# Field rows taken from the first pair-sum tile instead of a selector matmul of their own; row, square and layer-0 slots moved earlier and the PSUM use count reduced

A Trainium2 kernel in raw Bass, reviewed for correctness before it was run.

## The reference

~~~python
import numpy as np
import jax
import jax.numpy as jnp
def _softmax(x, axis=-1):
    return jax.nn.softmax(x, axis=axis)
def _gelu(x):
    return jax.nn.gelu(x, approximate=True)
def _silu(x):
    return jax.nn.silu(x)
def _sigmoid(x):
    return jax.nn.sigmoid(x)
def _layernorm(x, axis=-1, eps=1e-05):
    m = jnp.mean(x, axis=axis, keepdims=True)
    v = jnp.var(x, axis=axis, keepdims=True)
    return (x - m) / jnp.sqrt(v + eps)
def _scatter_add(tgt, idx, src, axis=0):
    return tgt.at[idx].add(src)
def _segment_sum(src, seg, n):
    return jax.ops.segment_sum(src, seg, n)
kernel_name = 'mk_dlrm_tower_d1_rec_r8_18cb6b'
def setup_inputs(seed: int=0):
    np.random.seed(seed)
    _w = jnp.asarray
    def _rec_inputs():
        import jax
        import jax.numpy as jnp
        _tk = jax.random.key(seed)
        dense_ctx = jax.random.normal(jax.random.fold_in(_tk, 190), (2048, 16), jnp.float32)
        ids = jnp.stack([jax.random.randint(jax.random.fold_in(_tk, 200 + f), (2048,), 0, v, jnp.int32) for f, v in enumerate([125000, 12500, 1000, 1000, 12500, 1250, 125000, 12500, 1000, 1250, 1250, 1000, 1250, 1250, 1250, 125000, 1000, 125000, 1250, 12500, 12500, 1000, 1000, 12500, 125000, 12500, 1250, 1250, 1000, 125000, 1000, 12500])], axis=1)
        tbl_0 = 0.05 * jax.random.normal(jax.random.fold_in(_tk, 500 + 0), (125000, 16), jnp.float32)
        tbl_1 = 0.05 * jax.random.normal(jax.random.fold_in(_tk, 500 + 1), (12500, 16), jnp.float32)
        tbl_2 = 0.05 * jax.random.normal(jax.random.fold_in(_tk, 500 + 2), (1000, 16), jnp.float32)
        tbl_3 = 0.05 * jax.random.normal(jax.random.fold_in(_tk, 500 + 3), (1000, 16), jnp.float32)
        tbl_4 = 0.05 * jax.random.normal(jax.random.fold_in(_tk, 500 + 4), (12500, 16), jnp.float32)
        tbl_5 = 0.05 * jax.random.normal(jax.random.fold_in(_tk, 500 + 5), (1250, 16), jnp.float32)
        tbl_6 = 0.05 * jax.random.normal(jax.random.fold_in(_tk, 500 + 6), (125000, 16), jnp.float32)
        tbl_7 = 0.05 * jax.random.normal(jax.random.fold_in(_tk, 500 + 7), (12500, 16), jnp.float32)
        tbl_8 = 0.05 * jax.random.normal(jax.random.fold_in(_tk, 500 + 8), (1000, 16), jnp.float32)
        tbl_9 = 0.05 * jax.random.normal(jax.random.fold_in(_tk, 500 + 9), (1250, 16), jnp.float32)
        tbl_10 = 0.05 * jax.random.normal(jax.random.fold_in(_tk, 500 + 10), (1250, 16), jnp.float32)
        tbl_11 = 0.05 * jax.random.normal(jax.random.fold_in(_tk, 500 + 11), (1000, 16), jnp.float32)
        tbl_12 = 0.05 * jax.random.normal(jax.random.fold_in(_tk, 500 + 12), (1250, 16), jnp.float32)
        tbl_13 = 0.05 * jax.random.normal(jax.random.fold_in(_tk, 500 + 13), (1250, 16), jnp.float32)
        tbl_14 = 0.05 * jax.random.normal(jax.random.fold_in(_tk, 500 + 14), (1250, 16), jnp.float32)
        tbl_15 = 0.05 * jax.random.normal(jax.random.fold_in(_tk, 500 + 15), (125000, 16), jnp.float32)
        tbl_16 = 0.05 * jax.random.normal(jax.random.fold_in(_tk, 500 + 16), (1000, 16), jnp.float32)
        tbl_17 = 0.05 * jax.random.normal(jax.random.fold_in(_tk, 500 + 17), (125000, 16), jnp.float32)
        tbl_18 = 0.05 * jax.random.normal(jax.random.fold_in(_tk, 500 + 18), (1250, 16), jnp.float32)
        tbl_19 = 0.05 * jax.random.normal(jax.random.fold_in(_tk, 500 + 19), (12500, 16), jnp.float32)
        tbl_20 = 0.05 * jax.random.normal(jax.random.fold_in(_tk, 500 + 20), (12500, 16), jnp.float32)
        tbl_21 = 0.05 * jax.random.normal(jax.random.fold_in(_tk, 500 + 21), (1000, 16), jnp.float32)
        tbl_22 = 0.05 * jax.random.normal(jax.random.fold_in(_tk, 500 + 22), (1000, 16), jnp.float32)
        tbl_23 = 0.05 * jax.random.normal(jax.random.fold_in(_tk, 500 + 23), (12500, 16), jnp.float32)
        tbl_24 = 0.05 * jax.random.normal(jax.random.fold_in(_tk, 500 + 24), (125000, 16), jnp.float32)
        tbl_25 = 0.05 * jax.random.normal(jax.random.fold_in(_tk, 500 + 25), (12500, 16), jnp.float32)
        tbl_26 = 0.05 * jax.random.normal(jax.random.fold_in(_tk, 500 + 26), (1250, 16), jnp.float32)
        tbl_27 = 0.05 * jax.random.normal(jax.random.fold_in(_tk, 500 + 27), (1250, 16), jnp.float32)
        tbl_28 = 0.05 * jax.random.normal(jax.random.fold_in(_tk, 500 + 28), (1000, 16), jnp.float32)
        tbl_29 = 0.05 * jax.random.normal(jax.random.fold_in(_tk, 500 + 29), (125000, 16), jnp.float32)
        tbl_30 = 0.05 * jax.random.normal(jax.random.fold_in(_tk, 500 + 30), (1000, 16), jnp.float32)
        tbl_31 = 0.05 * jax.random.normal(jax.random.fold_in(_tk, 500 + 31), (12500, 16), jnp.float32)
        _rk = jax.random.fold_in(_tk, 7)
        W_top1 = 0.0693375 * jax.random.normal(jax.random.fold_in(_tk, 801), (208, 512), jnp.float32)
        W_top2 = 0.0441942 * jax.random.normal(jax.random.fold_in(_tk, 802), (512, 256), jnp.float32)
        W_top3 = 0.0625 * jax.random.normal(jax.random.fold_in(_tk, 803), (256, 1), jnp.float32)
        b_top1 = jnp.zeros((512,), jnp.float32)
        b_top2 = jnp.zeros((256,), jnp.float32)
        return (dense_ctx, ids, tbl_0, tbl_1, tbl_2, tbl_3, tbl_4, tbl_5, tbl_6, tbl_7, tbl_8, tbl_9, tbl_10, tbl_11, tbl_12, tbl_13, tbl_14, tbl_15, tbl_16, tbl_17, tbl_18, tbl_19, tbl_20, tbl_21, tbl_22, tbl_23, tbl_24, tbl_25, tbl_26, tbl_27, tbl_28, tbl_29, tbl_30, tbl_31, W_top1, b_top1, W_top2, b_top2, W_top3)
    dense_ctx, ids, tbl_0, tbl_1, tbl_2, tbl_3, tbl_4, tbl_5, tbl_6, tbl_7, tbl_8, tbl_9, tbl_10, tbl_11, tbl_12, tbl_13, tbl_14, tbl_15, tbl_16, tbl_17, tbl_18, tbl_19, tbl_20, tbl_21, tbl_22, tbl_23, tbl_24, tbl_25, tbl_26, tbl_27, tbl_28, tbl_29, tbl_30, tbl_31, W_top1, b_top1, W_top2, b_top2, W_top3 = _rec_inputs()
    def _L0_rec_setup():
        import jax, jax.numpy as jnp
        import numpy as np
        B, M, D = (2048, 32, 16)
        LAYERS = [64, 64, 64]
        key = jax.random.key(seed)
        ks = jax.random.split(key, 4)
        inp = {'embeddings': jax.random.normal(ks[0], (B, M, D), dtype=jnp.float32)}
        hk_1 = M
        for i, hk in enumerate(LAYERS):
            scale = (2.0 / (M * hk_1 + hk)) ** 0.5
            inp[f'W{i}'] = jax.random.normal(ks[i + 1], (M, hk_1, hk), dtype=jnp.float32) * scale
            hk_1 = hk
        return inp
    _L0_rec_all = _L0_rec_setup()
    _L0_rec_in = {k: v for k, v in _L0_rec_all.items() if k in ('W0', 'W1', 'W2')}
    del _L0_rec_all
    return {'dense_ctx': dense_ctx, 'ids': ids, 'tbl_0': tbl_0, 'tbl_1': tbl_1, 'tbl_2': tbl_2, 'tbl_3': tbl_3, 'tbl_4': tbl_4, 'tbl_5': tbl_5, 'tbl_6': tbl_6, 'tbl_7': tbl_7, 'tbl_8': tbl_8, 'tbl_9': tbl_9, 'tbl_10': tbl_10, 'tbl_11': tbl_11, 'tbl_12': tbl_12, 'tbl_13': tbl_13, 'tbl_14': tbl_14, 'tbl_15': tbl_15, 'tbl_16': tbl_16, 'tbl_17': tbl_17, 'tbl_18': tbl_18, 'tbl_19': tbl_19, 'tbl_20': tbl_20, 'tbl_21': tbl_21, 'tbl_22': tbl_22, 'tbl_23': tbl_23, 'tbl_24': tbl_24, 'tbl_25': tbl_25, 'tbl_26': tbl_26, 'tbl_27': tbl_27, 'tbl_28': tbl_28, 'tbl_29': tbl_29, 'tbl_30': tbl_30, 'tbl_31': tbl_31, 'W_top1': W_top1, 'b_top1': b_top1, 'W_top2': W_top2, 'b_top2': b_top2, 'W_top3': W_top3, 'L0_rec_W0': _L0_rec_in['W0'], 'L0_rec_W1': _L0_rec_in['W1'], 'L0_rec_W2': _L0_rec_in['W2']}
def reference(dense_ctx, ids, tbl_0, tbl_1, tbl_2, tbl_3, tbl_4, tbl_5, tbl_6, tbl_7, tbl_8, tbl_9, tbl_10, tbl_11, tbl_12, tbl_13, tbl_14, tbl_15, tbl_16, tbl_17, tbl_18, tbl_19, tbl_20, tbl_21, tbl_22, tbl_23, tbl_24, tbl_25, tbl_26, tbl_27, tbl_28, tbl_29, tbl_30, tbl_31, W_top1, b_top1, W_top2, b_top2, W_top3, L0_rec_W0, L0_rec_W1, L0_rec_W2):
    import jax
    import jax.numpy as jnp
    def _L0_rec_ref(embeddings, W0, W1, W2):
        import jax, jax.numpy as jnp
        import numpy as np
        B, M, D = (2048, 32, 16)
        LAYERS = [64, 64, 64]
        x0 = embeddings
        xk = x0
        outs = []
        for W in (W0, W1, W2):
            xk = jax.nn.relu(jnp.einsum('bmd,bhd,mhk->bkd', x0, xk, W))
            outs.append(jnp.sum(xk, axis=2))
        return jnp.concatenate(outs, axis=1)
    e = jnp.stack([tbl_0[ids[:, 0]], tbl_1[ids[:, 1]], tbl_2[ids[:, 2]], tbl_3[ids[:, 3]], tbl_4[ids[:, 4]], tbl_5[ids[:, 5]], tbl_6[ids[:, 6]], tbl_7[ids[:, 7]], tbl_8[ids[:, 8]], tbl_9[ids[:, 9]], tbl_10[ids[:, 10]], tbl_11[ids[:, 11]], tbl_12[ids[:, 12]], tbl_13[ids[:, 13]], tbl_14[ids[:, 14]], tbl_15[ids[:, 15]], tbl_16[ids[:, 16]], tbl_17[ids[:, 17]], tbl_18[ids[:, 18]], tbl_19[ids[:, 19]], tbl_20[ids[:, 20]], tbl_21[ids[:, 21]], tbl_22[ids[:, 22]], tbl_23[ids[:, 23]], tbl_24[ids[:, 24]], tbl_25[ids[:, 25]], tbl_26[ids[:, 26]], tbl_27[ids[:, 27]], tbl_28[ids[:, 28]], tbl_29[ids[:, 29]], tbl_30[ids[:, 30]], tbl_31[ids[:, 31]]], axis=1)
    z = _L0_rec_ref(e, L0_rec_W0, L0_rec_W1, L0_rec_W2)
    z = z.reshape(z.shape[0], -1)
    h = jnp.concatenate([z, dense_ctx], axis=1)
    h = jnp.maximum(h @ W_top1 + b_top1, 0.0)
    h = jnp.maximum(h @ W_top2 + b_top2, 0.0)
    y = h @ W_top3
    return y
_drawn_inputs = setup_inputs
def setup_inputs(seed=0):
    import zlib
    import numpy as np
    out = dict(_drawn_inputs(seed))
    spreads = {'b_top1': (0.0, 2.0), 'b_top2': (0.0, 0.8)}
    factors = {'tbl_0': 8.0,
     'tbl_1': 8.0,
     'tbl_2': 8.0,
     'tbl_3': 8.0,
     'tbl_4': 8.0,
     'tbl_5': 8.0,
     'tbl_6': 8.0,
     'tbl_7': 8.0,
     'tbl_8': 8.0,
     'tbl_9': 8.0,
     'tbl_10': 8.0,
     'tbl_11': 8.0,
     'tbl_12': 8.0,
     'tbl_13': 8.0,
     'tbl_14': 8.0,
     'tbl_15': 8.0,
     'tbl_16': 8.0,
     'tbl_17': 8.0,
     'tbl_18': 8.0,
     'tbl_19': 8.0,
     'tbl_20': 8.0,
     'tbl_21': 8.0,
     'tbl_22': 8.0,
     'tbl_23': 8.0,
     'tbl_24': 8.0,
     'tbl_25': 8.0,
     'tbl_26': 8.0,
     'tbl_27': 8.0,
     'tbl_28': 8.0,
     'tbl_29': 8.0,
     'tbl_30': 8.0,
     'tbl_31': 8.0,
     'L0_rec_W0': 3.395,
     'L0_rec_W1': 8.0,
     'L0_rec_W2': 8.0,
     'dense_ctx': 7.29}
    for name, (base, spread) in spreads.items():
        noise = np.random.default_rng([zlib.crc32(name.encode()), seed]).standard_normal(out[name].shape)
        drawn = base * np.exp(spread * noise) if base else spread * noise
        out[name] = jnp.asarray(drawn.astype(out[name].dtype))
    for name, factor in factors.items():
        out[name] = (out[name] * factor).astype(out[name].dtype)
    return out
~~~

## The kernel before

This version passed the check below.

~~~python
from contextlib import ExitStack
import concourse.bass as bass
import numpy as np
from concourse import mybir
FP32 = mybir.dt.float32
F32R = mybir.dt.float32r
I32 = mybir.dt.int32
U32 = mybir.dt.uint32
ACT = mybir.ActivationFunctionType
ALU = mybir.AluOpType
AX = mybir.AxisListType
B, M, D, K = 2048, 32, 16, 64
NB = 128
BT = B // NB
BLK = 512
PAIRS = B * D // (2 * BLK)
H1, H2 = 512, 256
ND = 16
SHIFT_TILES = 5
NT = M * K // 128
DOUBLE = 8
SINGLE = NT - DOUBLE
PRODS = 4
BEHIND, AHEAD = 3, 2
REPEATED = list(range(6, NT, 3))
COPIED = [t for t in range(NT) if t not in REPEATED]
MLP = 3
STEP0, UNROLL, LOOPS = 3, 4, 6
FOLD = 128 * (SHIFT_TILES - 1) + M
LAST = PAIRS
LEAD = 4
SEQUENCE = {1: list(range(NT)), 2: list(range(DOUBLE, NT)) + list(range(DOUBLE))}
ORDER = ([(1, t) for t in SEQUENCE[1][:LEAD]]
         + [x for a, b in zip(SEQUENCE[2][:NT - LEAD], SEQUENCE[1][LEAD:]) for x in ((2, a), (1, b))]
         + [(2, t) for t in SEQUENCE[2][NT - LEAD:]])
SLOTS = len(ORDER)
ROWS_SLOT = {p - AHEAD: p for p, (layer, t) in enumerate(ORDER) if layer == 1 and t in REPEATED}
PREP_SLOT = 1
SQ_SLOT = {5: 0, 10: 1, 13: 2, 19: 3, 25: 4}
L0_SLOT = {9: 0, 13: 1, 17: 2, 22: 3, 28: 4}
FULL_SLOT = 7
SPLIT_HIGH_SLOT, SPLIT_LOW_SLOT = 22, 25
DENSE_SLOT = 20
MLP1_SLOT = {28: (0, 1), 29: (2, 3)}
MLP2_SLOT, MLP3_SLOT = 31, 4
X3_SLOT, X1_SLOT, X2_SLOT = 3, 29, 31
USES = len(REPEATED) + SHIFT_TILES + 2
USES_BEFORE = SHIFT_TILES + 2
def is_int(x):
    return isinstance(x, int)
def within(x, low, high):
    return not is_int(x) or low <= x <= high
class Step:
    def __init__(self, c, k):
        self.c, self.k = c, k
        self.s = UNROLL * c + (STEP0 + k)
        self.b = 2 * c + (STEP0 + k) // 2
        self.odd = (STEP0 + k) % 2
        evens = self.b + self.odd
        if is_int(self.s):
            self.event = 1 + 2 * max(self.b - 1, 0) + max(evens - 2, 0)
        else:
            self.event = 1 + 2 * (self.b - 1) + (evens - 2)
        self.use = USES * self.s + USES_BEFORE
        self.use_parity = (USES * (STEP0 + k) + USES_BEFORE) % 2
    def uses(self, slot):
        n = 0
        for t in range(slot + 1):
            found = []
            if t in ROWS_SLOT and self.unit(ROWS_SLOT[t]):
                found.append(("rows", self.unit(ROWS_SLOT[t])))
            if t in SQ_SLOT and within(self.s, 0, PAIRS - 2):
                found.append(("sums", SQ_SLOT[t]))
            if t == PREP_SLOT and within(self.s, 0, PAIRS - 2):
                found.append(("prep", None))
            if t == FULL_SLOT and within(self.s, 0, PAIRS - 2):
                found.append(("fields", None))
            n += len(found)
        n -= len(found)
        return [(kind, what, self.use + n + i, (self.use_parity + n + i) % 2)
                for i, (kind, what) in enumerate(found)]
    def use_of(self, kind, slot):
        return [index for k, _, index, _ in self.uses(slot) if k == kind][0]
    def of_parity(self, d):
        return self.c + ((STEP0 + self.k) // 2 + d) // 2 + 1
    def pair_parity(self, d):
        return (STEP0 + self.k + d) % 2
    def tile_parity(self, d=0):
        return ((STEP0 + self.k + d) // 2) % 2
    def at(self, d):
        if is_int(self.s):
            return peeled(self.s + d) if 0 <= self.s + d <= LAST else None
        return Step(self.c, self.k + d)
    def has(self, layer):
        return within(self.s, 0, PAIRS - 1) if layer == 1 else within(self.s, 1, LAST)
    def unit(self, pos):
        d, pos = pos // SLOTS, pos % SLOTS
        step = self.at(d) if d else self
        return Unit(step, pos) if step and step.has(ORDER[pos][0]) else None
class Unit:
    def __init__(self, step, pos):
        self.step, self.pos = step, pos
        self.layer, self.tile = ORDER[pos]
        d = 0 if self.layer == 1 else -1
        self.pair, self.pp, self.tp = step.s + d, step.pair_parity(d), step.tile_parity(d)
        self.first = self.tile == SEQUENCE[self.layer][0]
        self.last = self.tile == SEQUENCE[self.layer][-1]
        s = step.s
        before = sum(step.has(layer) for layer, _ in ORDER[:pos])
        self.index = (0 if is_int(s) and s == 0 else 2 * NT * s - NT) + before
        self.buf = before % PRODS
        self.place = self.tile - DOUBLE if self.tile >= DOUBLE else SINGLE + DOUBLE * self.pp + self.tile
def peeled(s):
    return Step((s - STEP0) // UNROLL, (s - STEP0) % UNROLL)
def run_steps(eng, one_step):
    for s in range(STEP0):
        one_step(None, peeled(s))
    with eng.Fori(0, LOOPS) as c:
        for k in range(UNROLL):
            one_step(c, Step(c, k))
    for s in range(STEP0 + UNROLL * LOOPS, LAST + 1):
        one_step(None, peeled(s))
def tower(nc, dense, ids, tables, w_top1, b_top1, w_top2, b_top2, w_top3, w0, w1, w2,
          sel_rows, sel_sums, sel_fold, identity, x0_rows, out):
    with ExitStack() as ctx:
        def sb(name, shape, dt=FP32):
            return ctx.enter_context(nc.sbuf_tensor(name, shape, dt))
        def pb(name, shape):
            return ctx.enter_context(nc.psum_tensor(name, shape, FP32))
        def sem(name):
            return ctx.enter_context(nc.semaphore(name))
        ident = sb("ident", [128, 128])
        ident_r = sb("ident_r", [128, 128], F32R)
        rows = sb("rows", [128, len(REPEATED) // 2, 128], F32R)
        sums = sb("sums", [64, SHIFT_TILES + 1, 128], F32R)
        u = sb("u", [128, SHIFT_TILES, K])
        wk = {1: sb("w1s", [128, NT, K]), 2: sb("w2s", [128, NT, K])}
        wt_a = sb("wt_a", [128, H1])
        wt_b = sb("wt_b", [K + ND + 1, H1])
        wt2 = sb("wt2", [128, H1 // 128, H2])
        wt3 = sb("wt3", [128, H2 // 128])
        bt2 = sb("bt2", [128, H2 // 128])
        idx = [sb(f"idx{i}", [128, M], I32) for i in range(2)]
        emb = sb("emb", [128, M, D])
        parts = sb("parts", [128, D, 2, 2, M], F32R)
        x0 = [sb(f"x0_{i}", [128, 2 * BLK], F32R) for i in range(2)]
        sq = [sb(f"sq{i}", [128, 2, BLK]) for i in range(2)]
        xk = {l: [sb(f"x{l}_{i}", [128, 2, BLK]) for i in range(2)] for l in (1, 2)}
        x3 = [sb(f"x3_{i}", [128, BLK]) for i in range(2)]
        fields = sb("fields", [M, 2, BLK])
        prod = sb("prod", [128, PRODS, 2, BLK])
        kept = sb("kept", [128, SINGLE + 2 * DOUBLE, 2, BLK])
        mixed = sb("mixed", [128, B])
        dense_t = mixed[64:64 + ND + 1, :]
        y = mixed[96:97, :]
        z2 = sb("z2", [128, 2, BLK])
        z = {1: [mixed[0:64, i * BLK:(i + 1) * BLK] for i in range(2)], 2: [z2[:, i, :] for i in range(2)]}
        zh23 = sb("zh23", [128, 2, 2 * NB])
        zh = {1: mixed[0:64, 2 * BLK:2 * BLK + 2 * NB], 2: zh23[:, 0, :], 3: zh23[:, 1, :]}
        zr12, zr3, z3b = sb("zr12", [128, NB]), sb("zr3", [128, NB]), sb("z3b", [K, NB])
        z3_dense = sb("z3_dense", [K + ND + 1, NB])
        h1 = sb("h1", [128, H1 // 128, NB])
        h2 = sb("h2", [128, H2 // 128, NB])
        def stage(place, p, shape):
            n = int(np.prod(shape))
            flat = kept[0:p, place:place + -(-n // (2 * BLK)), :, :].rearrange("p s h n -> p (s h n)")[:, 0:n]
            return flat.rearrange("p (a b) -> p a b", b=shape[1])
        rows_raw = stage(0, 128, (len(REPEATED) // 2, 128))
        sums_raw = stage(1, 64, (SHIFT_TILES + 1, 128))
        w0_in = stage(2, 128, (M * M // 128, K))
        dense_in = stage(3, 128, (BT, ND + 1))
        fold = stage(4, 128, (M * M // 128, FOLD))
        wide = pb("wide", [128, 2, 2, BLK])
        acc = [pb(f"acc{l}", [128, BLK]) for l in range(3)]
        exch = pb("exch", [128, BLK])
        WTOP_DMAS = 6
        s_ids = [sem(f"ids_loaded{i}") for i in range(2)]
        s_const = sem("consts_loaded")
        s_w0 = sem("w0_loaded")
        s_w12 = sem("w12_loaded")
        s_wtop = sem("wtop_loaded")
        s_gather = sem("gathered")
        s_go = sem("gather_may_start")
        s_sel = sem("selectors_ready")
        s_ones = sem("ones_ready")
        s_dtr = sem("dense_transposed")
        s_dt = sem("dense_t_ready")
        s_high = sem("high_ready")
        s_low = sem("low_ready")
        s_ev = sem("event_ready")
        s_taken = sem("event_taken")
        s_l0 = sem("l0_tile_done")
        s_wide = sem("wide_ready")
        s_took = sem("wide_taken")
        s_copied = {t: sem(f"rows_copied{t}") for t in COPIED}
        s_stored = sem("fields_stored")
        s_carry = sem("fields_seen")
        s_prod = sem("prod_ready")
        s_unit = sem("unit_done")
        s_x = {1: sem("x1_ready"), 2: sem("x2_ready"), 3: sem("x3_ready")}
        s_zm = {1: sem("z1_second"), 2: sem("z2_second")}
        s_z = {1: sem("z1_summed"), 2: sem("z2_summed"), 3: sem("z3_summed")}
        s_half = sem("z_halved")
        s_zr = sem("z_reduced")
        s_z3b = sem("z3_moved")
        s_z3 = sem("z3_joined")
        s_dense = sem("dense_picked")
        s_y = sem("y_ready")
        s_out = sem("out_stored")
        block = ctx.enter_context(nc.Block())
        @block.sync
        def _(sp):
            def load_ids(b, par):
                sp.dma_start(idx[par][:, :], ids[bass.ds(b * NB, NB), :]).then_inc(s_ids[par], 16)
            load_ids(0, 0)
            load_ids(1, 1)
            sp.dma_start(dense_in[:, :, 0:ND], dense.rearrange("(t p) f -> p t f", p=NB)).then_inc(s_const, 16)
            sp.dma_start(ident[:, :], identity).then_inc(s_const, 16)
            sp.dma_start(sums_raw[:, :, :], sel_sums).then_inc(s_const, 16)
            sp.dma_start(rows_raw[:, :, :], sel_rows).then_inc(s_const, 16)
            for l, w in ((1, w1), (2, w2)):
                for mi in range(2):
                    sp.dma_start(wk[l][64 * mi:64 * mi + 64, :, :],
                                 w.rearrange("(i two) h k -> two h i k", two=2)[mi]).then_inc(s_w12, 16)
            sp.dma_start(wt_a[:, :], w_top1[0:2 * K, :]).then_inc(s_wtop, 16)
            sp.dma_start(wt_b[0:K + ND, :], w_top1[2 * K:3 * K + ND, :]).then_inc(s_wtop, 16)
            sp.dma_start(wt_b[K + ND:K + ND + 1, :], b_top1.rearrange("(a n) -> a n", a=1)).then_inc(s_wtop, 16)
            sp.dma_start(wt2[:, :, :], w_top2.rearrange("(k p) n -> p k n", p=128)).then_inc(s_wtop, 16)
            sp.dma_start(wt3[:, :], w_top3.rearrange("(k p) n -> p (k n)", p=128),
                         allow_slow_non_contiguous=True).then_inc(s_wtop, 16)
            sp.dma_start(bt2[:, :], b_top2.rearrange("(k p) -> p k", p=128),
                         allow_slow_non_contiguous=True).then_inc(s_wtop, 16)
            def copy_rows(pair, pp, reader, t):
                if reader:
                    sp.wait_ge(s_prod, reader.index + 1)
                place = t - DOUBLE if t >= DOUBLE else SINGLE + DOUBLE * pp + t
                for r in range(2):
                    sp.dma_start(kept[64 * r:64 * r + 64, place, :, :],
                                 x0_rows[pp, 2 * t + r:2 * t + r + 1, :, :].to_broadcast([64, 2, BLK]))\
                        .then_inc(s_copied[t], 16)
            def store_fields(pair, pp, index):
                sp.wait_ge(s_took, index + 1)
                sp.dma_start(x0_rows[pp], fields[:, :, :]).then_inc(s_stored, 16)
            def await_fields(pair):
                sp.wait_ge(s_stored, 16 * (pair + 1))
                sp.sem_inc(s_carry, 1)
            store_fields(0, 0, 1)
            await_fields(0)
            for t in COPIED:
                if t < DOUBLE:
                    copy_rows(0, 0, None, t)
            def one_step(c, st):
                s, b = st.s, st.b
                if not st.odd:
                    if within(b, 2, BT):
                        sp.wait_ge(s_y, b - 1)
                        store(b - 2)
                    if within(b, 0, BT - 3):
                        sp.wait_ge(s_gather, 16 * M * (b + 1))
                        load_ids(b + 2, st.tile_parity())
                for t in COPIED:
                    if t >= DOUBLE and within(s, 0, PAIRS - 1):
                        copy_rows(s, st.pair_parity(0), st.unit(ORDER.index((2, t))), t)
                    if t == DOUBLE and within(s, 0, PAIRS - 2):
                        store_fields(s + 1, st.pair_parity(1), st.use_of("fields", FULL_SLOT))
                if within(s, 0, PAIRS - 2):
                    await_fields(s + 1)
                    for t in COPIED:
                        if t < DOUBLE:
                            copy_rows(s + 1, st.pair_parity(1), st.unit(ORDER.index((2, t))), t)
            def store(b):
                sp.dma_start(out.rearrange("b one -> one b")[:, bass.ds(b * NB, NB)], y[:, bass.ds(b * NB, NB)])\
                    .then_inc(s_out, 16)
            run_steps(sp, one_step)
            sp.wait_ge(s_y, BT)
            store(BT - 1)
            sp.wait_ge(s_out, 16 * BT)
        @block.gpsimd
        def _(pool):
            def gather(b, par, nth, lo, hi):
                if lo == 0:
                    pool.wait_ge(s_ids[par], 16 * nth)
                    if not is_int(b) or b > 0:
                        pool.wait_ge(s_low, b)
                        pool.wait_ge(s_high, b)
                pool.sem_inc(s_go, 1)
                for m in range(lo, hi):
                    pool.indirect_dma_start(
                        emb[:, m, :], None, tables[m],
                        bass.IndirectOffsetOnAxis(ap=idx[par][:, m:m + 1].bitcast(U32), axis=0)
                    ).then_inc(s_gather, 16)
            def z_of_layer(l, pair, pp, tp, b):
                p = 64 * l
                a_half, b_half = xk[l][pp][0:p, 0, :], xk[l][pp][0:p, 1, :]
                pool.wait_ge(s_x[l], pair + 1)
                if pp == 0:
                    if not is_int(b) or b >= 2:
                        pool.wait_ge(s_half, 3 * (b - 1))
                    pool.tensor_tensor(z[l][tp], a_half, b_half, ALU.add).then_inc(s_z[l], 1)
                else:
                    pool.wait_ge(s_z[l], pair)
                    pool.tensor_tensor(z[l][tp], z[l][tp], a_half, ALU.add).then_inc(s_zm[l], 1)
                    pool.wait_ge(s_zm[l], b + 1)
                    pool.tensor_tensor(z[l][tp], z[l][tp], b_half, ALU.add).then_inc(s_z[l], 1)
            def z_reduce(b, tp):
                pool.wait_ge(s_z[1], 2 * b + 2)
                pool.wait_ge(s_z[2], 2 * b + 2)
                for l in (1, 2):
                    pool.tensor_tensor(zh[l], z[l][tp][:, 0:2 * NB], z[l][tp][:, 2 * NB:4 * NB], ALU.add)\
                        .then_inc(s_half, 1)
                pool.wait_ge(s_half, 3 * b + 2)
                pool.tensor_tensor(zr12[:, :], zh[2][:, 0:NB], zh[2][:, NB:2 * NB], ALU.add).then_inc(s_zr, 1)
                pool.wait_ge(s_zr, 3 * b + 1)
                pool.tensor_tensor(zr12[0:64, :], zh[1][:, 0:NB], zh[1][:, NB:2 * NB], ALU.add).then_inc(s_zr, 1)
                pool.wait_ge(s_x[3], 2 * b + 2)
                pool.tensor_tensor(x3[0][:, :], x3[0][:, :], x3[1][:, :], ALU.add).then_inc(s_z[3], 1)
                pool.wait_ge(s_z[3], b + 1)
                pool.tensor_tensor(zh[3], x3[0][:, 0:2 * NB], x3[0][:, 2 * NB:4 * NB], ALU.add).then_inc(s_half, 1)
                pool.wait_ge(s_half, 3 * b + 3)
                pool.tensor_tensor(zr3[:, :], zh[3][:, 0:NB], zh[3][:, NB:2 * NB], ALU.add).then_inc(s_zr, 1)
                pool.wait_ge(s_zr, 3 * b + 3)
            def join_z3(b):
                pool.wait_ge(s_z3b, b + 1)
                pool.tensor_tensor(z3_dense[0:K, :], zr3[0:K, :], z3b[:, :], ALU.add).then_inc(s_z3, 1)
            pool.memset(dense_in[:, :, ND:ND + 1], 1.0).then_inc(s_ones, 1)
            gather(0, 0, 1, 0, M)
            gather(1, 1, 1, 0, M // 2)
            z_of_layer(1, 0, 0, 0, 0)
            def one_step(c, st):
                s, b = st.s, st.b
                if st.odd:
                    if within(b, 1, BT):
                        z_reduce(b - 1, st.tile_parity(-2))
                    if within(b, 0, BT - 3):
                        gather(b + 2, st.tile_parity(), st.of_parity(2), 0, M // 2)
                    if within(b, 1, BT):
                        join_z3(b - 1)
                else:
                    if within(b, 0, BT - 2):
                        gather(b + 1, st.tile_parity(2), None, M // 2, M)
                    if within(b, 2, BT):
                        pool.wait_ge(s_y, b - 1)
                if within(s, 0, PAIRS - 2):
                    z_of_layer(1, s + 1, st.pair_parity(1), st.tile_parity(1), b + st.odd)
                if within(s, 0, PAIRS - 1):
                    z_of_layer(2, s, st.pair_parity(0), st.tile_parity(), b)
            run_steps(pool, one_step)
            pool.wait_ge(s_y, BT - 1)
            z_reduce(BT - 1, (BT - 1) % 2)
            join_z3(BT - 1)
        @block.scalar
        def _(act):
            act.dma_start(w0_in[:, :, :], w0.rearrange("m h k -> (m h) k").rearrange("(a p) k -> p a k", p=128))\
                .then_inc(s_w0, 16)
            act.dma_start(fold[:, :, :], sel_fold).then_inc(s_w0, 16)
            def split_high(b):
                act.wait_ge(s_gather, 16 * M * (b + 1))
                nc.scalar.copy(parts[:, :, :, 0, :],
                               emb[:, :, :].rearrange("p m d -> p d m").unsqueeze(2)
                               .to_broadcast([128, D, 2, M])).then_inc(s_high, 1)
            def take_x0(index, buf, pp):
                act.wait_ge(s_wide, index + 1)
                nc.scalar.copy(x0[pp][:, :], wide[:, buf, :, :].rearrange("p h n -> p (h n)")).then_inc(s_took, 1)
            def square(index, buf, t, pair):
                p = 128 if t < SHIFT_TILES - 1 else M
                if t >= 2:
                    act.wait_ge(s_l0, SHIFT_TILES * pair + t - 1)
                elif not is_int(pair) or pair > 0:
                    act.wait_ge(s_l0, SHIFT_TILES * pair - t)
                act.wait_ge(s_wide, index + 1)
                nc.scalar.activation(sq[t % 2][0:p, :, :], wide[0:p, buf, :, :], ACT.Square).then_inc(s_took, 1)
            def evacuate(layer, st, d):
                nxt, pair, pp = layer + 1, st.s + d, st.pair_parity(d)
                if layer == 0:
                    act.wait_ge(s_l0, SHIFT_TILES * (pair + 1))
                else:
                    last = (st if layer == 1 else st.at(-1)).unit(ORDER.index((layer, SEQUENCE[layer][-1])))
                    act.wait_ge(s_unit, last.index + 1)
                if nxt == 3:
                    if pp == 0 and not (is_int(pair) and pair < 2):
                        act.wait_ge(s_half, 3 * (st.b - 1))
                    nc.scalar.activation(x3[pp][:, :], acc[2][:, :], ACT.Relu).then_inc(s_x[3], 1)
                    return
                if not is_int(pair) or pair >= 2:
                    user = st.at(-1).unit(ORDER.index((nxt, SEQUENCE[nxt][-1])))
                    act.wait_ge(s_prod, user.index + 1)
                    act.wait_ge(s_z[nxt], pair - 1)
                for half in range(2):
                    for copy in range(2):
                        last = nc.scalar.activation(xk[nxt][pp][64 * copy:64 * copy + 64, half, :],
                                                    acc[layer][64 * half:64 * half + 64, :], ACT.Relu)
                last.then_inc(s_x[nxt], 1)
            def keep_rows(index, buf, q):
                step = q.step if q.tile >= DOUBLE else q.step.at(-1)
                reader = step and step.unit(ORDER.index((2, q.tile)))
                if reader:
                    act.wait_ge(s_prod, reader.index + 1)
                act.wait_ge(s_wide, index + 1)
                nc.scalar.copy(kept[:, q.place, :, :], wide[:, buf, :, :]).then_inc(s_took, 1)
            def take_fields(index, buf, st):
                if st:
                    act.wait_ge(s_stored, 16 * (st.s + 1))
                act.wait_ge(s_wide, index + 1)
                nc.scalar.copy(fields[:, :, :], wide[0:M, buf, :, :]).then_inc(s_took, 1)
            def mlp_inputs(b):
                nc.scalar.copy(z3_dense[K:K + ND + 1, :], dense_t[:, bass.ds(b * NB, NB)]).then_inc(s_dense, 1)
                act.wait_ge(s_zr, 3 * b + 3)
                nc.scalar.copy(z3b[:, :], zr3[K:2 * K, :]).then_inc(s_z3b, 1)
            def mlp_event(e, n, b):
                act.wait_ge(s_ev, e + 1)
                if n == 0:
                    nc.scalar.activation(h1[:, :, :], exch[:, :].rearrange("p (m b) -> p m b", b=NB),
                                         ACT.Relu).then_inc(s_taken, 1)
                elif n == 1:
                    for j in range(H2 // 128):
                        last = nc.scalar.activation(h2[:, j, :], exch[:, j * NB:(j + 1) * NB], ACT.Relu,
                                                    bias=bt2[:, j:j + 1])
                    last.then_inc(s_taken, 1)
                else:
                    nc.scalar.copy(y[:, bass.ds(b * NB, NB)], exch[0:1, 0:NB]).then_inc(s_taken, 1)
                    act.wait_ge(s_taken, e + 1)
                    act.sem_inc(s_y, 1)
            act.wait_ge(s_ev, 1)
            nc.scalar.copy(u[:, 0:SHIFT_TILES - 1, :],
                           exch[:, 0:(SHIFT_TILES - 1) * K].rearrange("p (t k) -> p t k", k=K))
            nc.scalar.copy(u[0:M, SHIFT_TILES - 1, :],
                           exch[0:M, (SHIFT_TILES - 1) * K:SHIFT_TILES * K]).then_inc(s_taken, 1)
            split_high(0)
            take_x0(0, 0, 0)
            take_fields(1, 1, None)
            for t in range(SHIFT_TILES):
                square(2 + t, t % 2, t, 0)
            evacuate(0, peeled(0), 0)
            act.wait_ge(s_wtop, 16 * WTOP_DMAS)
            def one_step(c, st):
                s, b, e = st.s, st.b, st.event
                for slot in range(SLOTS):
                    for kind, what, index, buf in st.uses(slot):
                        if kind == "rows":
                            keep_rows(index, buf, what)
                        elif kind == "sums":
                            square(index, buf, what, s + 1)
                        elif kind == "prep":
                            take_x0(index, buf, st.pair_parity(1))
                        else:
                            take_fields(index, buf, st)
                    if slot == SPLIT_HIGH_SLOT and not st.odd and within(b, 0, BT - 2):
                        split_high(b + 1)
                    if st.odd and within(b, 1, BT):
                        if slot == DENSE_SLOT:
                            mlp_inputs(b - 1)
                        if slot in (max(MLP1_SLOT), MLP2_SLOT):
                            mlp_event(e, int(slot == MLP2_SLOT), b - 1)
                            e = e + 1
                    if not st.odd and slot == MLP3_SLOT and within(b, 2, BT):
                        mlp_event(e, 2, b - 2)
                        e = e + 1
                    if slot == X3_SLOT and within(s, 2, LAST):
                        evacuate(2, st, -2)
                    if slot == X1_SLOT and within(s, 0, PAIRS - 2):
                        evacuate(0, st, 1)
                    if slot == X2_SLOT and within(s, 0, PAIRS - 1):
                        evacuate(1, st, 0)
            run_steps(act, one_step)
            act.wait_ge(s_unit, 2 * NT * PAIRS)
            nc.scalar.activation(x3[1][:, :], acc[2][:, :], ACT.Relu).then_inc(s_x[3], 1)
            mlp_inputs(BT - 1)
            e = peeled(LAST).event + 1
            for n in range(MLP):
                mlp_event(e + n, n, BT - 1)
        @block.vector
        def _(dve):
            dve.wait_ge(s_const, 16 * 4)
            nc.vector.tensor_copy(sums[:, :, :], sums_raw[:, :, :]).then_inc(s_sel, 1)
            nc.vector.tensor_copy(rows[:, :, :], rows_raw[:, :, :]).then_inc(s_sel, 1)
            nc.vector.tensor_copy(ident_r[:, :], ident[:, :]).then_inc(s_sel, 1)
            dve.wait_ge(s_dtr, 1)
            nc.vector.tensor_copy(dense_t, wide[0:ND + 1, :, :, :].rearrange("p a b c -> p (a b c)"))\
                .then_inc(s_dt, 1)
            def split_low(b):
                dve.wait_ge(s_high, b + 1)
                nc.vector.tensor_tensor(parts[:, :, :, 1, :],
                                        emb[:, :, :].rearrange("p m d -> p d m").unsqueeze(2)
                                        .to_broadcast([128, D, 2, M]),
                                        parts[:, :, :, 0, :].bitcast(FP32), ALU.subtract).then_inc(s_low, 1)
            split_low(0)
            def products(q):
                if q.first:
                    dve.wait_ge(s_x[q.layer], q.pair + 1)
                if q.layer == 1 and q.tile in COPIED:
                    dve.wait_ge(s_copied[q.tile], 32 * (q.pair + 1))
                elif q.layer == 1:
                    dve.wait_ge(s_took, q.step.use_of("rows", q.pos - AHEAD) + 1)
                if not is_int(q.index) or q.index >= PRODS:
                    dve.wait_ge(s_unit, q.index - PRODS + 1)
                nc.vector.tensor_tensor(prod[:, q.buf, :, :], kept[:, q.place, :, :],
                                        xk[q.layer][q.pp][:, :, :], ALU.mult).then_inc(s_prod, 1)
            def one_step(c, st):
                for slot in range(SLOTS):
                    if slot == SPLIT_LOW_SLOT and not st.odd and within(st.b, 0, BT - 2):
                        split_low(st.b + 1)
                    q = st.unit(slot)
                    if q:
                        products(q)
            run_steps(dve, one_step)
        @block.tensor
        def _(pe):
            mm = nc.tensor.matmul
            def exchange(e):
                pe.wait_ge(s_taken, e)
            def buffer(index):
                if not is_int(index) or index >= 2:
                    pe.wait_ge(s_took, index - 1)
            def transpose(index, buf, pp, b):
                buffer(index)
                if pp == 0:
                    pe.wait_ge(s_low, b + 1)
                for i in range(D // 2):
                    last = mm(wide[:, buf, i // 4, i % 4 * NB:(i % 4 + 1) * NB],
                              parts[:, D // 2 * pp + i, :, :, :].rearrange("p a b m -> p (a b m)"), ident_r[:, :],
                              start=True, stop=True)
                last.then_inc(s_wide, 1)
            def sum_fields(index, buf, t, pp):
                buffer(index)
                for half in range(2):
                    last = mm(wide[:, buf, half, :], sums[:, t, :], x0[pp][0:64, half * BLK:(half + 1) * BLK],
                              start=True, stop=True)
                last.then_inc(s_wide, 1)
            def l0_tile(index, t, pair):
                p = 128 if t < SHIFT_TILES - 1 else M
                pe.wait_ge(s_took, index + 1)
                if t == 0 and not (is_int(pair) and pair == 0):
                    pe.wait_ge(s_x[1], pair)
                for half in range(2):
                    last = mm(acc[0][64 * half:64 * half + 64, :], u[0:p, t, :], sq[t % 2][0:p, half, :],
                              start=t == 0, stop=t == SHIFT_TILES - 1)
                last.then_inc(s_l0, 1)
            def repeat_rows(index, buf, q):
                buffer(index)
                n = REPEATED.index(q.tile)
                p = 64 * (n % 2)
                for half in range(2):
                    last = mm(wide[:, buf, half, :], rows[p:p + 64, n // 2, :],
                              x0[q.pp][p:p + 64, half * BLK:(half + 1) * BLK], start=True, stop=True)
                last.then_inc(s_wide, 1)
            def contract(q):
                pe.wait_ge(s_prod, q.index + 1)
                if q.first and not (is_int(q.pair) and q.pair == 0):
                    pe.wait_ge(s_x[q.layer + 1], q.pair)
                for half in range(2):
                    last = mm(acc[q.layer][64 * half:64 * half + 64, :], wk[q.layer][:, q.tile, :],
                              prod[:, q.buf, half, :], start=q.first, stop=q.last)
                last.then_inc(s_unit, 1)
            def mlp1(e, chunks, b):
                if 0 in chunks:
                    exchange(e)
                    pe.wait_ge(s_zr, 3 * (b + 1))
                    pe.wait_ge(s_z3, b + 1)
                    pe.wait_ge(s_dense, b + 1)
                for m in chunks:
                    c = slice(m * 128, (m + 1) * 128)
                    mm(exch[:, c], wt_a[:, c], zr12[:, :], start=True, stop=False)
                    last = mm(exch[:, c], wt_b[:, c], z3_dense[:, :], start=False, stop=True)
                if H1 // 128 - 1 in chunks:
                    last.then_inc(s_ev, 1)
            def mlp2(e):
                exchange(e)
                for j in range(H2 // 128):
                    for k in range(H1 // 128):
                        last = mm(exch[:, j * NB:(j + 1) * NB], wt2[:, k, j * 128:(j + 1) * 128], h1[:, k, :],
                                  start=k == 0, stop=k == H1 // 128 - 1)
                last.then_inc(s_ev, 1)
            def mlp3(e):
                exchange(e)
                for k in range(H2 // 128):
                    last = mm(exch[0:1, 0:NB], wt3[:, k:k + 1], h2[:, k, :], start=k == 0, stop=k == H2 // 128 - 1)
                last.then_inc(s_ev, 1)
            pe.wait_ge(s_const, 16 * 4)
            pe.wait_ge(s_ones, 1)
            for b in range(BT):
                last = nc.tensor.transpose(wide[0:ND + 1, b // 8, b // 4 % 2, (b % 4) * NB:(b % 4 + 1) * NB],
                                           dense_in[:, b, :], ident[:, :])
            last.then_inc(s_dtr, 1)
            pe.wait_ge(s_w0, 16 * 2)
            for t in range(SHIFT_TILES):
                p = 128 if t < SHIFT_TILES - 1 else M
                for a in range(M * M // 128):
                    last = mm(exch[0:p, t * K:(t + 1) * K], fold[:, a, t * 128:t * 128 + p], w0_in[:, a, :],
                              start=a == 0, stop=a == M * M // 128 - 1)
            last.then_inc(s_ev, 1)
            pe.wait_ge(s_sel, 3)
            pe.wait_ge(s_taken, 1)
            pe.wait_ge(s_dt, 1)
            transpose(0, 0, 0, 0)
            pe.wait_ge(s_took, 1)
            sum_fields(1, 1, SHIFT_TILES, 0)
            for t in range(SHIFT_TILES):
                sum_fields(2 + t, t % 2, t, 0)
                if t:
                    l0_tile(1 + t, t - 1, 0)
            l0_tile(1 + SHIFT_TILES, SHIFT_TILES - 1, 0)
            pe.wait_ge(s_w12, 16 * 4)
            pe.wait_ge(s_wtop, 16 * WTOP_DMAS)
            def one_step(c, st):
                s, b, e = st.s, st.b, st.event
                for slot in range(SLOTS):
                    behind = st.unit(slot - BEHIND)
                    if behind:
                        contract(behind)
                    if slot in L0_SLOT and within(s, 0, PAIRS - 2):
                        t = L0_SLOT[slot]
                        l0_tile(st.use_of("sums", [x for x in SQ_SLOT if SQ_SLOT[x] == t][0]), t, s + 1)
                    if slot == min(SQ_SLOT) and within(s, 0, PAIRS - 2):
                        pe.wait_ge(s_took, st.use_of("prep", PREP_SLOT) + 1)
                    for kind, what, index, buf in st.uses(slot):
                        if kind == "rows":
                            repeat_rows(index, buf, what)
                        elif kind == "prep":
                            transpose(index, buf, st.pair_parity(1), b + st.odd)
                        else:
                            sum_fields(index, buf, what if kind == "sums" else SHIFT_TILES,
                                       st.pair_parity(1))
                    if st.odd and within(b, 1, BT):
                        if slot in MLP1_SLOT:
                            mlp1(e, MLP1_SLOT[slot], b - 1)
                            if slot == max(MLP1_SLOT):
                                e = e + 1
                        if slot == MLP2_SLOT:
                            mlp2(e)
                            e = e + 1
                    if not st.odd and slot == MLP3_SLOT and within(b, 2, BT):
                        mlp3(e)
                        e = e + 1
            run_steps(pe, one_step)
            for i in range(BEHIND):
                contract(peeled(LAST).unit(SLOTS - BEHIND + i))
            e = peeled(LAST).event + 1
            for chunks in MLP1_SLOT.values():
                mlp1(e, chunks, BT - 1)
            mlp2(e + 1)
            mlp3(e + 2)
def kernel(**inputs):
    import numpy as _np
    import concourse.bacc as _bacc
    from concourse import mybir as _mybir
    from concourse.bass_utils import run_bass_kernel_spmd as _run
    nc = _bacc.Bacc("TRN2", target_bir_lowering=False, num_devices=1)
    arrays = {}
    def dram(name, a):
        a = _np.ascontiguousarray(a)
        arrays[f"in_{name}"] = a
        return nc.dram_tensor(f"in_{name}", a.shape, _mybir.dt.from_np(a.dtype), kind="ExternalInput").ap()
    args = {n: dram(n, inputs[n]) for n in inputs}
    p = _np.arange(128)[:, None, None]
    tile = _np.array(REPEATED).reshape(-1, 2).T[_np.arange(128) // 64][:, :, None]
    q = _np.arange(128)[None, None, :]
    sel_rows = (p % M == 2 * tile + q // 64).astype(_np.float32)
    p, t = p[:64], _np.arange(SHIFT_TILES)[None, :, None]
    shift = 4 * t + q // M
    sel_sums = ((p % M == q % M) | (p % M == (q % M + shift) % M)).astype(_np.float32)
    alone = (p % M == q % M).astype(_np.float32)
    sel_sums = _np.concatenate([sel_sums, alone], axis=1)
    m, h = _np.arange(M)[:, None, None], _np.arange(M)[None, :, None]
    col = _np.arange(FOLD)[None, None, :]
    shift, a = col // M, col % M
    z = (a + shift) % M
    pair = ((m == a) & (h == z)) | ((m == z) & (h == a) & (shift < M // 2))
    own = 1.0 * ((m == a) & (h == a)) - 0.5 * ((m == a) ^ (h == a))
    sel_fold = _np.where(shift == 0, own, 0.5 * pair).astype(_np.float32)
    sel_fold = sel_fold.reshape(M * M // 128, 128, FOLD).transpose(1, 0, 2)
    x0_rows = nc.dram_tensor("x0_rows", (2, M, 2, BLK), FP32, kind="Internal").ap()
    out = nc.dram_tensor("out_0", (B, 1), FP32, kind="ExternalOutput").ap()
    tower(nc, args["dense_ctx"], args["ids"], [args[f"tbl_{f}"] for f in range(M)],
          args["W_top1"], args["b_top1"], args["W_top2"], args["b_top2"], args["W_top3"],
          args["L0_rec_W0"], args["L0_rec_W1"], args["L0_rec_W2"],
          dram("sel_rows", sel_rows), dram("sel_sums", sel_sums), dram("sel_fold", sel_fold),
          dram("identity", _np.eye(128, dtype=_np.float32)), x0_rows, out)
    r = _run(nc, [arrays], core_ids=[0])
    return r.results[0]["out_0"]
~~~

## The change

The first 32 rows of pair-sum tile 0 have shift 0, so they already hold the field values that a separate selector matmul used to produce. The change drops that matmul and its PSUM use. ScalarE now copies `fields` out of the tile-0 buffer just before squaring it. The freed time is used to repeat rows four slots ahead of their products, to spread the squares and layer-0 contractions earlier, and to evacuate layer 0 at slot 27.

~~~diff
--- before.py
+++ after.py
@@ -20,9 +20,9 @@
 NT = M * K // 128
 DOUBLE = 8
 SINGLE = NT - DOUBLE
 PRODS = 4
-BEHIND, AHEAD = 3, 2
+BEHIND, AHEAD = 3, 4
 REPEATED = list(range(6, NT, 3))
 COPIED = [t for t in range(NT) if t not in REPEATED]
 MLP = 3
 STEP0, UNROLL, LOOPS = 3, 4, 6
@@ -35,18 +35,17 @@
          + [(2, t) for t in SEQUENCE[2][NT - LEAD:]])
 SLOTS = len(ORDER)
 ROWS_SLOT = {p - AHEAD: p for p, (layer, t) in enumerate(ORDER) if layer == 1 and t in REPEATED}
 PREP_SLOT = 1
-SQ_SLOT = {5: 0, 10: 1, 13: 2, 19: 3, 25: 4}
-L0_SLOT = {9: 0, 13: 1, 17: 2, 22: 3, 28: 4}
-FULL_SLOT = 7
+SQ_SLOT = {5: 0, 8: 1, 11: 2, 17: 3, 23: 4}
+L0_SLOT = {8: 0, 12: 1, 16: 2, 21: 3, 26: 4}
 SPLIT_HIGH_SLOT, SPLIT_LOW_SLOT = 22, 25
 DENSE_SLOT = 20
 MLP1_SLOT = {28: (0, 1), 29: (2, 3)}
 MLP2_SLOT, MLP3_SLOT = 31, 4
-X3_SLOT, X1_SLOT, X2_SLOT = 3, 29, 31
-USES = len(REPEATED) + SHIFT_TILES + 2
-USES_BEFORE = SHIFT_TILES + 2
+X3_SLOT, X1_SLOT, X2_SLOT = 3, 27, 31
+USES = len(REPEATED) + SHIFT_TILES + 1
+USES_BEFORE = SHIFT_TILES + 1
 def is_int(x):
     return isinstance(x, int)
 def within(x, low, high):
     return not is_int(x) or low <= x <= high
@@ -72,10 +71,8 @@
             if t in SQ_SLOT and within(self.s, 0, PAIRS - 2):
                 found.append(("sums", SQ_SLOT[t]))
             if t == PREP_SLOT and within(self.s, 0, PAIRS - 2):
                 found.append(("prep", None))
-            if t == FULL_SLOT and within(self.s, 0, PAIRS - 2):
-                found.append(("fields", None))
             n += len(found)
         n -= len(found)
         return [(kind, what, self.use + n + i, (self.use_parity + n + i) % 2)
                 for i, (kind, what) in enumerate(found)]
@@ -131,9 +128,9 @@
             return ctx.enter_context(nc.semaphore(name))
         ident = sb("ident", [128, 128])
         ident_r = sb("ident_r", [128, 128], F32R)
         rows = sb("rows", [128, len(REPEATED) // 2, 128], F32R)
-        sums = sb("sums", [64, SHIFT_TILES + 1, 128], F32R)
+        sums = sb("sums", [64, SHIFT_TILES, 128], F32R)
         u = sb("u", [128, SHIFT_TILES, K])
         wk = {1: sb("w1s", [128, NT, K]), 2: sb("w2s", [128, NT, K])}
         wt_a = sb("wt_a", [128, H1])
         wt_b = sb("wt_b", [K + ND + 1, H1])
@@ -165,9 +162,9 @@
             n = int(np.prod(shape))
             flat = kept[0:p, place:place + -(-n // (2 * BLK)), :, :].rearrange("p s h n -> p (s h n)")[:, 0:n]
             return flat.rearrange("p (a b) -> p a b", b=shape[1])
         rows_raw = stage(0, 128, (len(REPEATED) // 2, 128))
-        sums_raw = stage(1, 64, (SHIFT_TILES + 1, 128))
+        sums_raw = stage(1, 64, (SHIFT_TILES, 128))
         w0_in = stage(2, 128, (M * M // 128, K))
         dense_in = stage(3, 128, (BT, ND + 1))
         fold = stage(4, 128, (M * M // 128, FOLD))
         wide = pb("wide", [128, 2, 2, BLK])
@@ -261,9 +258,9 @@
                 for t in COPIED:
                     if t >= DOUBLE and within(s, 0, PAIRS - 1):
                         copy_rows(s, st.pair_parity(0), st.unit(ORDER.index((2, t))), t)
                     if t == DOUBLE and within(s, 0, PAIRS - 2):
-                        store_fields(s + 1, st.pair_parity(1), st.use_of("fields", FULL_SLOT))
+                        store_fields(s + 1, st.pair_parity(1), st.use_of("sums", min(SQ_SLOT)))
                 if within(s, 0, PAIRS - 2):
                     await_fields(s + 1)
                     for t in COPIED:
                         if t < DOUBLE:
@@ -367,8 +364,12 @@
                     act.wait_ge(s_l0, SHIFT_TILES * pair + t - 1)
                 elif not is_int(pair) or pair > 0:
                     act.wait_ge(s_l0, SHIFT_TILES * pair - t)
                 act.wait_ge(s_wide, index + 1)
+                if t == 0:
+                    if not is_int(pair) or pair > 0:
+                        act.wait_ge(s_stored, 16 * pair)
+                    nc.scalar.copy(fields[:, :, :], wide[0:M, buf, :, :])
                 nc.scalar.activation(sq[t % 2][0:p, :, :], wide[0:p, buf, :, :], ACT.Square).then_inc(s_took, 1)
             def evacuate(layer, st, d):
                 nxt, pair, pp = layer + 1, st.s + d, st.pair_parity(d)
                 if layer == 0:
@@ -396,13 +397,8 @@
                 if reader:
                     act.wait_ge(s_prod, reader.index + 1)
                 act.wait_ge(s_wide, index + 1)
                 nc.scalar.copy(kept[:, q.place, :, :], wide[:, buf, :, :]).then_inc(s_took, 1)
-            def take_fields(index, buf, st):
-                if st:
-                    act.wait_ge(s_stored, 16 * (st.s + 1))
-                act.wait_ge(s_wide, index + 1)
-                nc.scalar.copy(fields[:, :, :], wide[0:M, buf, :, :]).then_inc(s_took, 1)
             def mlp_inputs(b):
                 nc.scalar.copy(z3_dense[K:K + ND + 1, :], dense_t[:, bass.ds(b * NB, NB)]).then_inc(s_dense, 1)
                 act.wait_ge(s_zr, 3 * b + 3)
                 nc.scalar.copy(z3b[:, :], zr3[K:2 * K, :]).then_inc(s_z3b, 1)
@@ -426,11 +422,10 @@
             nc.scalar.copy(u[0:M, SHIFT_TILES - 1, :],
                            exch[0:M, (SHIFT_TILES - 1) * K:SHIFT_TILES * K]).then_inc(s_taken, 1)
             split_high(0)
             take_x0(0, 0, 0)
-            take_fields(1, 1, None)
             for t in range(SHIFT_TILES):
-                square(2 + t, t % 2, t, 0)
+                square(1 + t, (1 + t) % 2, t, 0)
             evacuate(0, peeled(0), 0)
             act.wait_ge(s_wtop, 16 * WTOP_DMAS)
             def one_step(c, st):
                 s, b, e = st.s, st.b, st.event
@@ -439,12 +434,10 @@
                         if kind == "rows":
                             keep_rows(index, buf, what)
                         elif kind == "sums":
                             square(index, buf, what, s + 1)
-                        elif kind == "prep":
+                        else:
                             take_x0(index, buf, st.pair_parity(1))
-                        else:
-                            take_fields(index, buf, st)
                     if slot == SPLIT_HIGH_SLOT and not st.odd and within(b, 0, BT - 2):
                         split_high(b + 1)
                     if st.odd and within(b, 1, BT):
                         if slot == DENSE_SLOT:
@@ -592,14 +585,13 @@
             pe.wait_ge(s_taken, 1)
             pe.wait_ge(s_dt, 1)
             transpose(0, 0, 0, 0)
             pe.wait_ge(s_took, 1)
-            sum_fields(1, 1, SHIFT_TILES, 0)
             for t in range(SHIFT_TILES):
-                sum_fields(2 + t, t % 2, t, 0)
+                sum_fields(1 + t, (1 + t) % 2, t, 0)
                 if t:
-                    l0_tile(1 + t, t - 1, 0)
-            l0_tile(1 + SHIFT_TILES, SHIFT_TILES - 1, 0)
+                    l0_tile(t, t - 1, 0)
+            l0_tile(SHIFT_TILES, SHIFT_TILES - 1, 0)
             pe.wait_ge(s_w12, 16 * 4)
             pe.wait_ge(s_wtop, 16 * WTOP_DMAS)
             def one_step(c, st):
                 s, b, e = st.s, st.b, st.event
@@ -617,10 +609,9 @@
                             repeat_rows(index, buf, what)
                         elif kind == "prep":
                             transpose(index, buf, st.pair_parity(1), b + st.odd)
                         else:
-                            sum_fields(index, buf, what if kind == "sums" else SHIFT_TILES,
-                                       st.pair_parity(1))
+                            sum_fields(index, buf, what, st.pair_parity(1))
                     if st.odd and within(b, 1, BT):
                         if slot in MLP1_SLOT:
                             mlp1(e, MLP1_SLOT[slot], b - 1)
                             if slot == max(MLP1_SLOT):
@@ -657,10 +648,8 @@
     sel_rows = (p % M == 2 * tile + q // 64).astype(_np.float32)
     p, t = p[:64], _np.arange(SHIFT_TILES)[None, :, None]
     shift = 4 * t + q // M
     sel_sums = ((p % M == q % M) | (p % M == (q % M + shift) % M)).astype(_np.float32)
-    alone = (p % M == q % M).astype(_np.float32)
-    sel_sums = _np.concatenate([sel_sums, alone], axis=1)
     m, h = _np.arange(M)[:, None, None], _np.arange(M)[None, :, None]
     col = _np.arange(FOLD)[None, None, :]
     shift, a = col // M, col % M
     z = (a + shift) % M
~~~

## The check

The check is the build for the chip, then a run in the instruction-level simulator with its race detector on. The run must end, and the outputs must be finite and agree with the reference within bounds. The ways it can end:

A. it passes
B. a data race: two accesses to the same memory (SBUF, PSUM or DRAM) that nothing orders, a PSUM bank conflict among them
C. a semaphore race: a wait that different increments can meet, or an increment or clear that is not ordered with a wait and can change what the wait sees
D. deadlock or hang: instructions wait on each other for ever, whether the build finds the cycle, the simulator stops, or the run times out
E. NaN or inf turns up in an output or on the way
F. wrong values: finite, but they differ from the reference by more than the check allows
G. a read of memory that was never written or still holds another tile's data, or an access out of bounds
H. the build refuses the kernel: no space, an operand or instruction that the hardware rules do not allow, or a check of the builder such as low-precision accumulation
I. the chip stops the program with an error

## The review, before the run

**Use numbering of `wide`.** `REPEATED` is [6, 9, 12, 15], so `USES` = 4+5+1 = 10 and `USES_BEFORE` = 5+1 = 6. Rows sit at positions 9, 15, 21 and 27, so with `AHEAD` = 4 they are made at slots 5, 11, 17 and 23. Per step the offsets are:
- prep 0, rows6 1, sums0 2, sums1 3, rows9 4
- sums2 5, rows12 6, sums3 7, rows15 8, sums4 9

That is ten uses. Startup uses 0 (transpose) and 1 to 5 (sums), so step 0 starts at 6. TensorE and ScalarE both iterate `st.uses(slot)`, rows before sums. 10s+6 is even, so buffer parity holds across loop trips. Step 31 has only its four rows. The prologue's `square(1 + t, (1 + t) % 2, ...)`, `sum_fields(1 + t, ...)` and `l0_tile(t, t - 1, 0)` agree.

**`fields` value.** `sel_sums` for t=0, q<32 has shift 0. The two comparisons are equal and joined by a boolean or, so the entry is 1.0 and not 2.0. The copied rows equal the old `alone` result. Shapes shrink to (64, 5, 128) in the host array, `sums` and `sums_raw` alike.

**`fields` ordering.** ScalarE writes after `act.wait_ge(s_stored, 16 * pair)`, so the store of pair-1 has landed. The copy has no increment of its own. SP waits on the following Square's `s_took`, and both run in order on ScalarE. `evacuate` already relies on an increment carried by the last of several activations. `store_fields(0, 0, 1)` waits for 2, which is now sums tile 0. In the steps `use_of("sums", 5)` filters by kind, so it selects 10s+8 and not the row use in the same slot. TensorE's reuse of that buffer waits on the same Square, so it also covers the copy's read.

**DRAM `x0_rows`.** The store of pair s+1 overwrites the half that pair s-1 was copied from. By slot 5 of step s ScalarE has passed slot 31 of step s-1. That slot waits for the contraction at position 27, hence for every `s_copied` wait of pair s-1 (the last is tile 14, position 25). The earlier slot is still safe.

**`sq` and layer 0.** Squares are at 5, 8, 11, 17, 23 and contractions at 8, 12, 16, 21, 26. Square 2 needs contraction 0 (slot 8 before 11), square 3 needs 1 (12 before 17), and square 4 needs 2 (16 before 23). Contraction 4 at slot 26 precedes `X1_SLOT` 27. `xk[1]` is still guarded by `s_prod` and `s_z`, and `acc[0]` by `s_x[1]`.

**`kept` rows.** Overwriting tiles 9, 12, 15 at slots 11, 17, 23 waits for the layer-2 readers at positions 6, 12, 18, all earlier. Tile 6 is double-buffered and waits for position 30 of the previous step.

**Deadlock.** The product at position p needs rows from slot p-4 and the contraction at TensorE slot p-1. TensorE slot p needs only product p-3. Two-deep `wide` waits always name a use at an earlier slot, or one already taken earlier in the same slot. SP blocks on sums0 before issuing copies 10, 11, 13, 14. Sums0 needs products only up to position 2, so no cycle closes.

**`x0` reuse.** `take_x0` waits for the current transpose, which follows every older TensorE reader in order.

**Least trusted place.** In step 0, pair 1's copies of tiles below 8 have no reader to wait for. The earlier store drops one ordering: previously product 3 was known done (slot 6 before `FULL_SLOT` 7), now only product 2. So `s_copied[3]` can receive pair-1 increments without a formal edge from VectorE's wait for 32. Tiles 4, 5 and 7 were already in that position in the version that passed. Destinations differ by parity, and `await_fields(1)` still sits between the two sets.

Build: all references to `FULL_SLOT` and `take_fields` are gone, and SBUF use shrinks. Numerics are unchanged.

Chances: A 86%, B 4%, C 3%, D 3%, E 0.5%, F 2%, G 0.5%, H 0.5%, I 0.5%.

Forecast: A

## The result

The version passed the check.

## Which parts matter

Each of these was run through the same check:

- the change without its part at lines 24 to 41 (from `BEHIND, AHEAD = 3, 2`) of the kernel before: passed the check
- the change without its part at lines 371 to 404 (from `nc.scalar.activation(sq[t % 2][0:p, :, :], wide[0:p, buf, :, :], ACT.S`) of the kernel before: read memory that it had not written, or went out of bounds ("RuntimeError: Attempt to read data for sbuf tensor fields (id: 32) accessed memory that's uninitialized")

## Why

The change moves the writer of `fields` into the tile-0 square and renumbers the uses of the `wide` buffers. Both parts hold.

**The field values.** For t = 0 and q < 32 the shift `4 * t + q // M` is 0. The two comparisons of `sel_sums` then coincide and are joined by `|`, so the entry is 1 and not 2. Rows 0 to 31 of sum tile 0 therefore equal the old `alone` product.

**Who writes `fields`.** The only writer is now `nc.scalar.copy(fields[:, :, :], wide[0:M, buf, :, :])` inside `square`. The run without lines 371 to 404 bears it out. The calls to `take_fields` were gone and the new copy was absent, and the simulator stopped on a read of `fields` that was "uninitialized". The first store in code order is `store_fields(0, 0, 1)`. Its wait, `s_took` at 2, is still met by the Square of use 1, so the count alone does not show that the field data exists.

**When `fields` may be read or rewritten.** The copy stands before the Square on the same engine, and the Square's `.then_inc(s_took, 1)` releases the store. In the other direction, `act.wait_ge(s_stored, 16 * pair)` holds the copy until the previous pair's store has landed. Putting the copy behind the Square and its increment would have raced with the store. That was not run. The wait on `s_stored` repeats an ordering that the code already has: sum tile 0 at TensorE slot 5 follows the contraction at position 2, and the rows of that product were copied only after `await_fields` had seen that store.

**PSUM reuse.** TensorE reuses a buffer after `pe.wait_ge(s_took, index - 1)`. The Square's increment covers the copy too, since both read the same buffer in order.

**Use numbers.** The transpose and five sums take uses 0 to 5, so `USES_BEFORE` is 6. A full step has four rows, five sums and one transpose, so `USES` is 10. Both numbers are even, so the parity is the same on every trip. Keeping 11 and 7 would have made the waits in the steps name uses that had not been issued, and would probably have hung. This was not run.

**The scratch in DRAM.** The store of pair s+1 overwrites the half that held pair s-1. It waits for the first square of step s. ScalarE reaches that only after `X2_SLOT` of step s-1, which waits for the contraction at position 27. That lies behind every `s_copied` wait of pair s-1.

**The slot tables.** The run without lines 24 to 41 restored `AHEAD` = 2 and the old `SQ_SLOT` and `L0_SLOT`, and it passed. The merged copy therefore does not depend on the new tables. In that run the last layer-0 contraction sat at TensorE slot 28 while ScalarE evacuated at slot 27. ScalarE waits there for a later-numbered slot. That is harmless, because up to that contraction TensorE's slot 28 waits only for the square at slot 25 and the product at position 25. For a hang, what matters is whether a cycle closes, not which slot number is lower.

**Not settled.** In step 0 the copies of pair 1 for tiles below 8 have no layer-2 reader to wait for. The store before them now shows only that the product at position 2 is done, where it used to show position 3. By the formal edges, nothing therefore orders pair 1's increments of `s_copied[3]` behind VectorE's wait for 32, though `await_fields(1)` still sits between the two sets. The check accepted this, and accepted tiles 4, 5 and 7 in the same place in the version before. No run isolates it, and none shows whether the change saves time.

## On a chip

The Trainium skill's DMA page (DMA: Bandwidth & Descriptors) says DMAs need not complete in issue order, and that a wait can pass early when two DMAs in flight share a semaphore. At the step-0 wait on `s_copied[3]`, pair 0's and pair 1's copies share a semaphore, but `await_fields(1)` sits between the two sets. Nothing shown includes a run on a chip.

## The review in hindsight

The forecast of A was right. Two steps decided it. One was the count of `wide` uses, with ten per step starting at 6. The other was the ordering of `fields`: the copy has no increment of its own, and SP waits for the Square that follows it. The run without that copy confirmed that nothing else fills `fields` before it is read.

The review also lists "Contraction 4 at slot 26 precedes `X1_SLOT` 27" among its safe points. The run with the old tables had that contraction at slot 28 and still passed, so this order is not required. Its own deadlock paragraph, which follows who needs which product, is the argument that carries over.

The place it trusted least, the step-0 increments on `s_copied[3]`, is a fair reading of the code. The check did not object to it.

## What to carry to other kernels

When one result is merged into the producer of another, list every remaining writer of each buffer and check that the reader's semaphore is raised after that write. A count that is still met does not show that the data was written: here, with the copy left out, the simulator reported an uninitialized read of `fields`. When uses of a rotating buffer are removed, recount the uses per trip and before the loop, and check that the parity stays the same across trips. For a move in a slot table, check which orderings it drops, as the earlier store here dropped one on product 3, and whether a cycle of waits closes; a wait on a later-numbered slot of another engine can be harmless.
